# Cross-attention, quantized projection, grouped-query attention and LoRA linear block

A Trainium2 kernel in raw Bass, and a series of changes to it. Each change is traced through the code, then its result is given.

The kernel first runs a 32-head cross-attention in 64 steps of two heads by two batch tiles: a first pass of eight steps, a `Fori` loop and a last pass with `it = LOOPS - 1`. The last pass starts the second layer, whose work is written as named items that each engine takes from lists such as `plan`. In the projections TensorE multiplies float32r operands split into a high and a low part, three products per result, and it accumulates in eight one-bank PSUM tensors. ScalarE copies results out and makes high parts, VectorE makes the low parts, the loop's high parts of the weights, the norms and the residual sums, GpSimd does powers and bias sums, and the sync engine loads data. The engines are ordered only by explicit semaphores, and many buffers and banks serve several purposes in turn.

## The inputs

The reference program's inputs, by name, type and shape:

~~~text
x: float32 [8, 128, 512]
ctx_4096: float32 [8, 128, 512]
mask_BxSxS2_bk0: bool [8, 128, 128]
L0_xattn_position_bias: float32 [32, 128, 128]
L0_xattn_ln_weight: float32 [512]
L0_xattn_w_q: float32 [4096, 512]
L0_xattn_w_k: float32 [4096, 512]
L0_xattn_w_v: float32 [4096, 512]
L0_xattn_w_out: float32 [512, 4096]
L0_ffn_weight: float32 [512, 512]
L1_xattn_Wq: float32 [512, 512]
L1_xattn_Wk: float32 [512, 128]
L1_xattn_Wv: float32 [512, 128]
L1_xattn_Wo: float32 [512, 512]
L1_ffn_lora_A: float32 [8, 16, 512]
L1_ffn_lora_B: float32 [8, 512, 16]
L1_ffn_W: float32 [512, 512]
L1_ffn_bias: float32 [512]
L1_ffn_lora_weights: float32 [8]
~~~

## The kernel

This version passes the check below. Parts that the changes do not touch are left out, as marked.

~~~python
from contextlib import ExitStack
import concourse.bass as bass
from concourse import mybir
F32 = mybir.dt.float32
F32R = mybir.dt.float32r
BF16 = mybir.dt.bfloat16
F16 = mybir.dt.float16
U8 = mybir.dt.uint8
U32 = mybir.dt.uint32
ALU = mybir.AluOpType
ACT = mybir.ActivationFunctionType
AX_X = mybir.AxisListType.X
P = 128
B = 8
TOK = B * P
D = 512
DC = D // P
H0 = 32
GH = 2
G = H0 // GH
PAIRS = B // 2
U = 2 * GH
UC = U * P
STEPS = G * PAIRS
PER_LOOP = 2 * PAIRS
LOOPS = STEPS // PER_LOOP
HALF = TOK // 2
WCOLS = DC * GH * P
EPS = 1e-5
NEG = 1e30
QMAX = 127.0
ROUND = 1.5 * 2.0 ** 23
H1, HD1, KVH = 32, 16, 8
HPC = P // HD1
SCALE1 = float(HD1) ** -0.5
LORA_SCALE = 2.0
TINY = 1e-30
def wait(eng, sem, count):
    if isinstance(count, int) and count <= 0:
        return
    eng.wait_ge(sem, count)
def build_program(nc, x, ctxT, w0, pos_bias, mask, lnw, ffn_w, wq1, wkv1, wo1, lora_a,
                  lora_b, lora_w, w1T, bias1, out):
    with ExitStack() as whole:
        def sem(name):
            return whole.enter_context(nc.semaphore(name))
        def psum(name):
            return whole.enter_context(nc.psum_tensor(name, [P, UC], F32))
        def sb(name, shape, dt, stack=whole):
            return stack.enter_context(nc.sbuf_tensor(name, shape, dt))
# ... lines 51 to 55 left out
        y = sb("y", [P, B, D], F32)
        cT = [sb(f"cT_{n}", [P, DC, TOK], F32R) for n in ("hi", "lo")]
        craw = sb("craw", [P, 2, DC, HALF], F32)
        wscale = sb("wscale", [P, DC], F32)
        winv = sb("winv", [P, DC], F32)
        mhalf = sb("mhalf", [P, B], F32)
        loraw = sb("loraw", [P, 1], F32)
        st1 = [sb(f"st1_{i}", [P, 2, 6], F32) for i in range(3)]
        mv1 = [sb(f"mv1_{i}", [P, 2, 2], F32) for i in range(3)]
        ve1 = [sb(f"ve1_{i}", [P, 2], F32) for i in range(3)]
        rs1 = [sb(f"rs1_{i}", [P, 2], F32) for i in range(3)]
        amax = sb("amax", [P, 2], F32)
        ascale = sb("ascale", [P, 2], F32)
        ainv = sb("ainv", [P, 2], F32)
        wv0 = [sb(f"wv0_{n}", [P, DC, GH * P], F32R) for n in ("hi", "lo")]
        def bank_of(b):
            return banks[3 + b % 3]
        l0 = ExitStack()
        def s0(name, shape, dt):
            return sb(name, shape, dt, l0)
        wv = [wv0, [s0(f"wv1_{n}", [P, DC, GH * P], F32R) for n in ("hi", "lo")]]
        xT = [s0(f"xT_{n}", [P, DC, TOK], F32R) for n in ("hi", "lo")]
        wq = [s0(f"wq_{n}", [P, GH, DC, P], F32R) for n in ("hi", "lo")]
        wk = [s0(f"wk_{n}", [P, GH, DC, P], F32R) for n in ("hi", "lo")]
        wo = [[s0(f"wo{i}_{n}", [P, GH, D], F32R) for n in ("hi", "lo")] for i in range(2)]
        raw = {m: s0(f"raw_{m}", [P, WCOLS], F32) for m in "qkvo"}
        qT = s0("qT", [P, GH, TOK], F32)
        kT = s0("kT", [P, GH, TOK], F32)
        V = s0("V", [P, B, GH * P], F32)
        pb = [s0(f"pb{i}", [P, GH, P], F32) for i in range(2)]
# ... lines 86 to 88 left out
        S = s0("S", [P, 2, GH, P], F32)
        Pr = s0("Pr", [P, U, P], F32)
        PT = s0("PT", [P, UC], F32)
# ... lines 92 to 95 left out
        def tiles4(flat):
            return flat.rearrange("p (b n) -> p b n", b=4)
# ... lines 98 to 104 left out
        rs = s0("rs", [P, B], F32)
        rve = s0("rve", [P, B], F32)
        vn = s0("vn", [P, B], F32)
        mse = s0("mse", [P, B], F32)
        r2 = s0("r2", [P, B], F32)
        w_in = {m: sem(f"w_in_{m}") for m in "qkvo"}
        pb_in = [sem(f"pb_in{i}") for i in range(2)]
        c_in = [sem(f"c_in{i}") for i in range(4)]
        x_in = [sem(f"x_in{i}") for i in range(4)]
        mask_in, lnw_in = sem("mask_in"), sem("lnw_in")
        split = {m: sem(f"split_{m}") for m in "qkvo"}
        w_hi = sem("w_hi")
        hi0, c_hi, c_split = sem("hi0"), sem("c_hi"), sem("c_split")
        half_set, ident0, ident_done = sem("half_set"), sem("ident0"), sem("ident_done")
        mb_done, stat_done, aggr_done, ve_done = sem("mb_done"), sem("stat_done"), sem("aggr_done"), sem("ve_done")
        rs_done, h_done, rve_done, mse_done = sem("rs_done"), sem("h_done"), sem("rve_done"), sem("mse_done")
        r2_done, xn_done, xt_done = sem("r2_done"), sem("xn_done"), sem("xt_done")
        xhi_done, x_split, y_init = sem("xhi_done"), sem("x_split"), sem("y_init")
        q_done, k_done, v_done = sem("q_done"), sem("k_done"), sem("v_done")
        q_out, k_out, v_out = sem("q_out"), sem("k_out"), sem("v_out")
        comb_done, sc_done, biased, maxed = sem("comb_done"), sem("sc_done"), sem("biased"), sem("maxed")
        exp_done, recip_done, rsum_done, normed = sem("exp_done"), sem("recip_done"), sem("rsum_done"), sem("normed")
        t_done, pt_out, pv_done = sem("t_done"), sem("pt_out"), sem("pv_done")
        ahi_done, a_split, o_done, y_added = sem("ahi_done"), sem("a_split"), sem("o_done"), sem("y_added")
        stored = sem("stored")
# ... lines 130 to 162 left out
        M, PTB, OB, SC = banks[0:2], banks[2:4], banks[4:6], banks[6:8]
# ... lines 164 to 175 left out
        m_out = sem("m_out0"), sem("m_out1")
        xq_done, o16_done, x2_done, hB_done, hC_done = (sem("xq_done"), sem("o16_done"), sem("x2_done"), sem("hB_done"),
                                                        sem("hC_done"))
        s1_done, max1_done, exp1_done = sem("s1_done"), sem("max1_done"), sem("exp1_done")
        t1_done, pv1_done, o1_done = sem("t1_done"), sem("pv1_done"), sem("o1_done")
        pt1_out = sem("pt1_out0"), sem("pt1_out1")
        bias_added, x4_done = sem("bias_added"), sem("x4_done")
        MISC = ("ffn_w", "v_transpose", "lora", "ffn_transpose", "ffn_product", "transpose", "q_product", "o_transpose", "wo_product", "w1_product")
        UNITS = 2 * DC
        ALL_UNITS = UNITS * B
        early = [("stats", 0, 0), ("quant", 0), ("ffn_w", 0), ("ffn_w", 1), ("ffn_w", 2), ("ffn_w", 3),
                 ("ffn_transpose", 0), ("ffn_product", 0), ("ffn_product", 1), ("v_transpose", 0), ("v_transpose", 1)]
        early += [("stats", 0, 1), ("norm2", 0)]
        plan = [("transpose", 0, 2), ("transpose", 1, 2), ("lora", 0), ("lora", 1), ("q_product", 0, 0),
                ("q_product", 0, 1), ("scores", 0), ("scores", 1), ("exps", 0)]
        beside = {n: [] for n in range(ALL_UNITS + UNITS)}
        for c in range(DC):
            if c >= 2:
                beside[c] += [("lora", c)]
            beside[c + 3] += [("w1_split", c)]
        for i in range(2):
            beside[i + 1] += [("wo_split", i)]
        for b in range(B):
            for i, item in enumerate([("o_norm", b), ("o_transpose", b), ("wo_product", b), ("stats", b, 2),
                                      ("norm3", b), ("transpose", b, 3), ("w1_product", b)]):
                beside[UNITS * (b + 1) + i] += [item]
        for p in range(1, PAIRS):
            for i, item in ((0, ("stats", p, 0)), (1, ("quant", p)), (3, ("ffn_transpose", p)),
                            (4, ("ffn_product", 2 * p)), (4, ("ffn_product", 2 * p + 1)), (7, ("stats", p, 1)),
                            (8, ("norm2", p)), (9, ("transpose", 2 * p, 2)), (9, ("transpose", 2 * p + 1, 2)),
                            (11, ("q_product", p, 0)), (13, ("q_product", p, 1))):
                beside[2 * UNITS * (p - 1) + i] += [item]
        for n in range(ALL_UNITS + UNITS):
            if n + 2 < ALL_UNITS:
# ... lines 210 to 223 left out
        def left(item):
            k = misc_at[item]
            return m_out[k % 2], k // 2 + 1
        def copied_by_dve(n):
            return n % 4 == 3
        block = whole.enter_context(nc.Block())
        def stat_cols(item):
            return slice(item[1] % 2, item[1] % 2 + 1) if item[2] == 2 else slice(0, 2)
        def is_last(it):
            return isinstance(it, int) and it == LOOPS - 1
        def steps(eng, step):
            for u in range(PER_LOOP):
                step(0, u)
            with eng.Fori(1, LOOPS - 1) as it:
                for u in range(PER_LOOP):
                    step(it, u)
            for u in range(PER_LOOP):
                step(LOOPS - 1, u)
        def qk_task(u):
            s = u % PAIRS
            return s % 2, (1 if s < 2 else 0)
        def c_part(i):
            return slice(2 * (i % 2), 2 * (i % 2) + 2), slice(i // 2 * HALF, (i // 2 + 1) * HALF)
        @block.sync
        def _(sp):
            def load(m, g, count):
                wait(sp, split[m], count)
                src = w0[bass.ds(g * 4 + "qkvo".index(m), 1)].rearrange("a p n -> p (a n)")
                sp.dma_start(raw[m][:, :], src).then_inc(w_in[m], 16)
            def load_x(i):
                sp.dma_start(y[:, 2 * i:2 * i + 2, :], x[2 * i:2 * i + 2].rearrange("b p d -> p b d")).then_inc(x_in[i], 16)
            def load_c(i):
                chunks = slice(2 * (i % 2), 2 * (i % 2) + 2)
                sp.dma_start(craw[:, i // 2, chunks], ctxT[:, i // 2, chunks]).then_inc(c_in[i], 16)
            load_x(0)
            load_x(1)
# ... lines 260 to 279 left out
            sp.dma_start(big_raw, ffn_w).then_inc(ffn_in, 16)
            def group(it, par):
                g = it * 2 + par
                if not is_last(it):
                    load("v", g + 2, g + 2)
                if not (is_last(it) and par == 1):
                    load("q", g + 1, 2 * (g + 1))
                    load("k", g + 1, 2 * (g + 1))
                    load("o", g + 1, g + 1)
                    wait(sp, comb_done, PAIRS * g)
                    sp.dma_start(pb[1 - par][:, :, :],
                                 pos_bias[bass.ds(g + 1, 1)].rearrange("a p h k -> p (a h) k"))\
                        .then_inc(pb_in[1 - par], 16)
# ... lines 293 to 299 left out
            for w, names, landed in ((wq1, "qk", wq1_in), (wo1, "vo", wo1_in)):
                for i, m in enumerate(names):
                    sp.wait_ge(split[m], 2 * G if w is wq1 else G)
                    sp.dma_start(raw[m][:, :].rearrange("p (c n) -> p c n", c=2), w[:, 2 * i:2 * i + 2]).then_inc(landed, 16)
            sp.wait_ge(*left(("ffn_w", DC - 1)))
            sp.dma_start(big_raw, w1T).then_inc(w1_in, 16)
            sp.wait_ge(q_done, STEPS)
            sp.wait_ge(k_done, STEPS)
            sp.dma_start(biasb[:, :], bias1.partition_broadcast(P)).then_inc(bias_in, 16)
            sp.wait_ge(k1_split, 2)
# ... lines 310 to 326 left out
        def _(pool):
# ... lines 328 to 335 left out
            def powers(half):
                tiles = slice(4 * half, 4 * half + 4)
                pool.wait_ge(ve_done, half + 1)
                pool.tensor_tensor(rs[:, tiles], ve[:, tiles], mhalf[:, tiles], ALU.pow).then_inc(rs_done, 1)
                pool.wait_ge(mse_done, half + 1)
                pool.tensor_tensor(r2[:, tiles], mse[:, tiles], mhalf[:, tiles], ALU.pow).then_inc(r2_done, 1)
            def start_y(tiles):
                for b in tiles:
                    pool.wait_ge(h_done, b + 1)
                    pool.tensor_tensor(y[:, b, :], y[:, b, :], hx[b // 4][:, b % 4, :], ALU.add).then_inc(y_init, 1)
            powers(0)
            start_y((0, 1))
            powers(1)
            start_y(range(2, B))
            pool.wait_ge(mb_done, 2)
            def step(it, u):
                t, par, s = it * PER_LOOP + u, u // PAIRS, u % PAIRS
                if s == 0:
                    wait(pool, pb_in[par], 16 * (it + 1))
                wait(pool, biased, t)
                pool.tensor_tensor(comb[:, :, :, :],
                                   pb[par][:, :, :].unsqueeze(1).to_broadcast([P, 2, GH, P]),
                                   mb[:, 2 * s:2 * s + 2, :].unsqueeze(2).to_broadcast([P, 2, GH, P]),
                                   ALU.add).then_inc(comb_done, 1)
            steps(pool, step)
# ... lines 361 to 391 left out
        def _(act):
            def copy(dst, src, done):
                act.activation(dst, src, ACT.Copy).then_inc(done, 1)
            def evac_qk(done, n, bank, dst, h, half, said):
                wait(act, done, n)
                copy(dst[:, h, half * HALF:(half + 1) * HALF], bank[:, :], said)
            def evac_v(n, s):
                wait(act, v_done, n)
                copy(V[:, 2 * s:2 * s + 2, :], pV[:, :].rearrange("p (b n) -> p b n", b=2), v_out)
            def hi_c(i):
                act.wait_ge(c_in[i], 16)
                chunks, cols = c_part(i)
                copy(cT[0][:, chunks, cols], craw[:, i // 2, chunks], c_hi)
            def hi_x(b):
                act.wait_ge(xt_done, b + 1)
                copy(xT[0][:, :, b * P:(b + 1) * P], bank_of(b)[:, :].rearrange("p (c n) -> p c n", c=DC), xhi_done)
            act.wait_ge(w_in["k"], 16)
            copy(flat4(wk[0]), raw["k"][:, :], hi0)
            hi_c(0)
            hi_c(1)
            act.wait_ge(w_in["v"], 16)
            copy(flat3(wv[0][0]), raw["v"][:, :], hi0)
            for b in range(4):
                hi_x(b)
            act.wait_ge(w_in["q"], 16)
            copy(flat4(wq[0]), raw["q"][:, :], hi0)
            evac_qk(k_done, 1, pK, kT, 0, 0, k_out)
            evac_qk(k_done, 2, pK, kT, 1, 0, k_out)
            hi_c(2)
            hi_c(3)
            act.wait_ge(xt_done, 4)
            evac_v(1, 0)
            evac_v(2, 1)
            act.wait_ge(y_init, 4)
            evac_qk(q_done, 1, pQ, qT, 0, 0, q_out)
            evac_qk(q_done, 2, pQ, qT, 1, 0, q_out)
            for b in range(4, B):
                hi_x(b)
            evac_v(3, 2)
            evac_v(4, 3)
            act.wait_ge(w_in["v"], 32)
            copy(flat3(wv[1][0]), raw["v"][:, :], hi0)
            act.wait_ge(w_in["o"], 16)
            copy(flat3(wo[0][0]), raw["o"][:, :], hi0)
            def task(item):
                kind = item[0]
                n = item[1] if len(item) > 1 else 0
                if kind in MISC:
                    k = misc_at[item]
                    m = M[k % 2]
                if kind in ("transpose", "o_transpose"):
                    dst = oT if kind == "o_transpose" else x3T
                    w = slice(0, P)
                    if kind == "transpose" and item[2] == 2:
                        dst, w = x2T, slice((n % 2) * P, (n % 2 + 1) * P)
                    act.wait_ge(m_done, k + 1)
                    copy(dst[0][:, :, w], m[:, :].rearrange("p (c n) -> p c n", c=DC), m_hi)
                elif kind == "q_product":
                    act.wait_ge(m_done, k + 1)
                    c = 2 * item[2]
                    act.activation(q1T[n % 2][0][:, c:c + 2, :], m[:, :].rearrange("p (c n) -> p c n", c=2), ACT.Copy,
                                   scale=SCALE1).then_inc(m_hi, 1)
                elif kind == "ffn_w":
                    act.wait_ge(m_done, k + 1)
                    copy(ffnT[:, n, :], m[:, :], m_out[k % 2])
                elif kind == "v_transpose":
                    act.wait_ge(m_done, k + 1)
                    copy(v1[:, 4 * n:4 * n + 4, :], m[:, :].rearrange("p (b n) -> p b n", b=4), m_out[k % 2])
                elif kind == "wq_split":
                    act.wait_ge(wq1_in, 32)
                    act.wait_ge(q_done, STEPS)
                    copy(wq1s[0][:, 2 * n:2 * n + 2, :], raw["qk"[n]][:, :].rearrange("p (c n) -> p c n", c=2), wq1_hi)
                elif kind == "wo_split":
                    act.wait_ge(wo1_in, 32)
                    act.wait_ge(o_done, STEPS)
                    copy(wo1s[0][:, 2 * n:2 * n + 2, :], raw["vo"[n]][:, :].rearrange("p (c n) -> p c n", c=2), wo1_hi)
                elif kind == "w1_split":
                    act.wait_ge(w1_merged, n + 1)
                    copy(w1s[0][:, n, :], big_raw[:, n, :], w1_hi)
                elif kind == "exps":
                    act.wait_ge(max1_done, n + 1)
                    wait(act, t1_done, n - 1)
                    if n % UNITS == 0:
                        wait(act, o1_done, n // UNITS - 1)
                    for i in range(U):
                        j = n % UNITS * U + i
                        act.activation(Pr1[:, n % 2, i, :], SC[n % 2][:, i * P:(i + 1) * P], ACT.Exp,
                                       bias=nm1[:, n % 2, i:i + 1], accum_out=sum1[:, n // UNITS % 2, j:j + 1])\
                            .then_inc(exp1_done, 1)
                elif kind == "probs_t" and not copied_by_dve(n):
                    act.wait_ge(t1_done, n + 1)
                    wait(act, pv1_done, n - 1)
                    copy(PT1[:, n % 2, :], PTB[n % 2][:, :], pt1_out[n % 2])
            def step(it, u):
# ... lines 486 to 508 left out
                wait(act, pv_done, t + 1)
                copy(aT[0][:, :, :], pA[:, :].rearrange("p (u n) -> p u n", u=U), ahi_done)
                if not (is_last(it) and u >= PAIRS):
                    evac_v(t + 5, s)
                elif s < 2:
                    act.wait_ge(kv_done, s + 1)
                    copy(k1T[0][:, s * HALF:(s + 1) * HALF], pV[:, :], k1_hi)
                elif s == 2:
                    task(("ffn_w", 0))
                    task(("ffn_w", 1))
                    act.wait_ge(wsb_done, 1)
                    copy(wsb[:, :], pV[:, :], wsb_out)
                    task(("wq_split", 0))
                    task(("wq_split", 1))
                else:
                    task(("v_transpose", 0))
                    task(("v_transpose", 1))
            steps(act, step)
            for item in plan:
                task(item)
        @block.tensor
        def _(pe):
            TERMS = [(0, 0), (0, 1), (1, 0)]
            def project(bank, w, acts, h, half, done):
                n = 0
                for a, b in TERMS:
                    for c in range(DC):
                        mm = pe.matmul(bank[:, :], w[a][:, h, c, :], acts[b][:, c, half * HALF:(half + 1) * HALF],
                                       start=(n == 0), stop=(n == 3 * DC - 1))
                        n += 1
                mm.then_inc(done, 1)
            def project_kv(bank, cols, half):
                n = 0
                for a, b in TERMS:
                    for c in range(DC):
                        mm = pe.matmul(bank[:, :], wkv1s[a][:, c, cols], cT[b][:, c, half * HALF:(half + 1) * HALF],
                                       start=(n == 0), stop=(n == 3 * DC - 1))
                        n += 1
                mm.then_inc(kv_done, 1)
            def v_part(par, s, todo):
                for n in todo:
                    i, k = divmod(n, 3 * DC)
                    (a, w), c = TERMS[k // DC], k % DC
                    b = 2 * s + i
                    mm = pe.matmul(pV[:, i * GH * P:(i + 1) * GH * P], cT[a][:, c, b * P:(b + 1) * P],
                                   wv[par][w][:, c, :], start=(k == 0), stop=(k == 3 * DC - 1))
                return mm
            def transpose_x(half):
                for i in range(4):
                    b = 4 * half + i
                    pe.wait_ge(xn_done, b + 1)
                    wait(pe, x_split, b - 2)
                    for c in range(DC):
                        mm = pe.transpose(bank_of(b)[:, c * P:(c + 1) * P], xn[half][:, i, c * P:(c + 1) * P], ident[:, :])
                    mm.then_inc(xt_done, 1)
            def first_v(s):
                wait(pe, v_out, s)
                v_part(0, s, range(6 * DC)).then_inc(v_done, 1)
            pe.wait_ge(ident_done, 1)
            transpose_x(0)
            pe.wait_ge(split["k"], 2)
            pe.wait_ge(c_split, 2)
            project(pK, wk, cT, 0, 0, k_done)
            pe.wait_ge(k_out, 1)
            project(pK, wk, cT, 1, 0, k_done)
            pe.wait_ge(split["v"], 1)
            first_v(0)
            pe.wait_ge(split["q"], 2)
            pe.wait_ge(x_split, 4)
            project(pQ, wq, xT, 0, 0, q_done)
            first_v(1)
            pe.wait_ge(q_out, 1)
            project(pQ, wq, xT, 1, 0, q_done)
            transpose_x(1)
            pe.wait_ge(c_split, 4)
            first_v(2)
            first_v(3)
            def task(item):
                kind = item[0]
                n = item[1] if len(item) > 1 else 0
                if kind in MISC:
                    k = misc_at[item]
                    m = M[k % 2]
                    if k < 2:
                        pe.wait_ge(v1_out, k + 1)
                    wait(pe, m_out[k % 2], k // 2)
                if kind == "ffn_transpose":
                    pe.wait_ge(xq_done, n + 1)
# ... lines 597 to 639 left out
                elif kind == "scores":
                    b, c, hf = n // UNITS, n // 2 % DC, n % 2
                    if n % (2 * UNITS) == 0:
                        pe.wait_ge(*left(("q_product", b // 2, 1)))
                        pe.wait_ge(kd_in[b // 2 % 2], 16 * 2 * KVH * (b // 4 + 1))
                    if n < 2:
# ... lines 646 to 660 left out
                elif kind == "pv":
                    b, c, hf = n // UNITS, n // 2 % DC, n % 2
                    if n % UNITS == 0:
                        pe.wait_ge(*left(("v_transpose", 1)))
                        wait(pe, o1_done, b - 1)
                    pe.wait_ge(pt1_out[n % 2], n // 2 + 1)
# ... lines 667 to 688 left out
                            mm = pe.matmul(m[:, :], src[a][:, c, :], w1[w][:, c, :], start=(j == 0), stop=(j == 3 * DC - 1))
                            j += 1
                    mm.then_inc(m_done, 1)
            def step(it, u):
                t, par, s = it * PER_LOOP + u, u // PAIRS, u % PAIRS
                g = it * 2 + par
                last = is_last(it)
                n = min(t + 2, STEPS) if isinstance(t, int) else t + 2
                wait(pe, q_out, n)
                wait(pe, k_out, n)
                wait(pe, biased, t)
                if isinstance(it, int) and t == 0:
                    pe.wait_ge(x_split, B)
                for i in range(U):
                    b, h = 2 * s + i // GH, i % GH
                    mm = pe.matmul(pS[:, i * P:(i + 1) * P], qT[:, h, b * P:(b + 1) * P],
                                   kT[:, h, b * P:(b + 1) * P], start=True, stop=True)
                mm.then_inc(sc_done, 1)
                if not (last and u >= PER_LOOP - 2):
                    h, half = qk_task(u)
                    if s >= 2:
                        wait(pe, split["q"], 2 * (g + 1) + h + 1)
                        wait(pe, split["k"], 2 * (g + 1) + h + 1)
                    project(pQ, wq, xT, h, half, q_done)
                    project(pK, wk, cT, h, half, k_done)
                elif s == 2:
                    pe.wait_ge(q_out, STEPS)
                    pe.wait_ge(k_out, STEPS)
                    for i in range(2):
                        project_kv(banks[i], slice(P, 2 * P), i)
                else:
                    for c in (2, 3):
                        task(("ffn_w", c))
                    task(("ffn_transpose", 0))
                wait(pe, normed, t + 1)
                for i in range(U):
# ... lines 725 to 727 left out
                if has_v:
                    if s == 0:
                        wait(pe, split["v"], g + 2)
                    wait(pe, v_out, t + 4)
                    v_part(1 - par, s, range(8))
# ... lines 733 to 748 left out
                    project_kv(pV, slice(0, P), s)
                elif s == 2:
                    task(("ffn_w", 0))
                    task(("ffn_w", 1))
                    pe.wait_ge(k1_split, 2)
                    pe.wait_ge(pchain, 1)
                    pe.wait_ge(diag_done, DC)
                    for c in range(DC):
                        mm = pe.matmul(pV[:, c * P:(c + 1) * P], ones[:, :], wsdiag[:, c * P:(c + 1) * P],
                                       start=True, stop=True)
                    mm.then_inc(wsb_done, 1)
                else:
                    for item in (("ffn_product", 0), ("ffn_product", 1), ("v_transpose", 0), ("v_transpose", 1)):
                        task(item)
                if s == 0:
                    wait(pe, split["o"], g + 1)
                wait(pe, a_split, t + 1)
                wait(pe, y_added, 2 * t)
                for i in range(2):
                    n = 0
                    for a, w in TERMS:
                        for h in range(GH):
                            mm = pe.matmul(pY[i][:, :], aT[a][:, i * GH + h, :], wo[par][w][:, h, :],
                                           start=(n == 0), stop=(n == 3 * GH - 1))
                            n += 1
                mm.then_inc(o_done, 1)
            steps(pe, step)
            for item in plan:
                task(item)
        @block.vector
        def _(dve):
            def sub_hi(dst, src, hi, done, n=1):
                dve.tensor_tensor(dst, src, hi.bitcast(F32), ALU.subtract).then_inc(done, n)
            def lo_c(i):
                dve.wait_ge(c_hi, i + 1)
                chunks, cols = c_part(i)
                sub_hi(cT[1][:, chunks, cols], craw[:, i // 2, chunks], cT[0][:, chunks, cols], c_split)
            def stats(half):
                for b in range(4 * half, 4 * half + 4):
                    if b % 2 == 0:
                        dve.wait_ge(x_in[b // 2], 16)
                    dve.bn_stats(st6[:, b, :], y[:, b, :]).then_inc(stat_done, 1)
                for b in range(4 * half, 4 * half + 4):
                    dve.wait_ge(stat_done, b + 1)
                    dve.bn_aggr(mv[:, b, :], st6[:, b, :]).then_inc(aggr_done, 1)
                tiles = slice(4 * half, 4 * half + 4)
                dve.wait_ge(aggr_done, 4 * half + 4)
                dve.tensor_scalar(ve[:, tiles], mv[:, tiles, 1], EPS, None, ALU.add).then_inc(ve_done, 1)
                dve.wait_ge(ve_done, half + 1)
                dve.reciprocal(rve[:, tiles], ve[:, tiles]).then_inc(rve_done, 1)
                dve.wait_ge(rve_done, 2 * half + 1)
                dve.tensor_tensor(vn[:, tiles], mv[:, tiles, 1], rve[:, tiles], ALU.mult).then_inc(rve_done, 1)
                dve.wait_ge(rve_done, 2 * half + 2)
                dve.tensor_scalar(mse[:, tiles], vn[:, tiles], EPS, None, ALU.add).then_inc(mse_done, 1)
            def layernorm(half):
                dve.wait_ge(rs_done, half + 1)
                for b in range(4 * half, 4 * half + 4):
                    dve.tensor_scalar(hx[half][:, b % 4, :], y[:, b, :], mv[:, b, 0:1], rs[:, b:b + 1],
                                      ALU.subtract, ALU.mult).then_inc(h_done, 1)
            def rmsnorm(half):
                dve.wait_ge(r2_done, half + 1)
                dve.wait_ge(lnw_in, 16)
                for b in range(4 * half, 4 * half + 4):
                    dve.wait_ge(h_done, b + 1)
                    dve.scalar_tensor_tensor(xn[half][:, b % 4, :], hx[half][:, b % 4, :], r2[:, b:b + 1], lnwb,
                                             ALU.mult, ALU.mult).then_inc(xn_done, 1)
            def lo_x(half):
                for b in range(4 * half, 4 * half + 4):
                    dve.wait_ge(xhi_done, b + 1)
                    sub_hi(xT[1][:, :, b * P:(b + 1) * P], bank_of(b)[:, :].rearrange("p (c n) -> p c n", c=DC),
                           xT[0][:, :, b * P:(b + 1) * P], x_split)
            stats(0)
            dve.wait_ge(hi0, 1)
            sub_hi(flat4(wk[1]), raw["k"][:, :], flat4(wk[0]), split["k"], 2)
            layernorm(0)
            rmsnorm(0)
            lo_c(0)
            lo_c(1)
            stats(1)
            dve.wait_ge(hi0, 2)
            sub_hi(flat3(wv[0][1]), raw["v"][:, :], flat3(wv[0][0]), split["v"])
            lo_x(0)
            dve.wait_ge(c_split, 2)
            layernorm(1)
            dve.wait_ge(hi0, 3)
            sub_hi(flat4(wq[1]), raw["q"][:, :], flat4(wq[0]), split["q"], 2)
            lo_c(2)
            lo_c(3)
            dve.wait_ge(c_split, 4)
            rmsnorm(1)
            dve.wait_ge(mask_in, 16)
            dve.tensor_reduce(seen[:, :], mask8[:, :, :], AX_X, ALU.max).then_inc(mb_done, 1)
            dve.tensor_scalar(mb[:, :, :], mask8[:, :, :], NEG, -NEG, ALU.mult, ALU.add).then_inc(mb_done, 1)
            lo_x(1)
            def split_more():
                dve.wait_ge(hi0, 4)
                sub_hi(flat3(wv[1][1]), raw["v"][:, :], flat3(wv[1][0]), split["v"])
                dve.wait_ge(hi0, 5)
                sub_hi(flat3(wo[0][1]), raw["o"][:, :], flat3(wo[0][0]), split["o"])
            def round_ffn():
                dve.wait_ge(ffn_in, 16)
# ... lines 850 to 858 left out
                dve.wait_ge(wq_chain, 2 + DC)
                dve.tensor_scalar(big_raw, big_raw, ROUND, None, ALU.subtract).then_inc(wmax_done, 1)
            def add_y(o_count, s, i):
                wait(dve, o_done, o_count)
                b = 2 * s + i
                dve.tensor_tensor(y[:, b, :], pY[i][:, :], y[:, b, :], ALU.add).then_inc(y_added, 1)
            links = [0]
            def link(ins):
                links[0] += 1
                ins.then_inc(chain, 1)
                dve.wait_ge(chain, links[0])
            his = [0]
            def quant_end(p):
                for i in range(2):
                    dve.tensor_scalar(hA[:, i, :], hA[:, i, :], ainv[:, i:i + 1], ROUND, ALU.mult, ALU.add)\
                        .then_inc(chain, 1)
                links[0] += 2
                dve.wait_ge(chain, links[0])
                dve.tensor_scalar(xq[:, :, :], hA[:, :, :], ROUND, None, ALU.subtract).then_inc(xq_done, 1)
            def task(item):
                kind = item[0]
                n = item[1] if len(item) > 1 else 0
# ... lines 881 to 883 left out
                if kind == "stats":
# ... lines 885 to 900 left out
                    cols = stat_cols(item)
                    dve.tensor_scalar(ve1[w][:, cols], mv1[w][:, cols, 1], EPS, None, ALU.add).then_inc(ve1_done, 1)
                elif kind in ("quant", "norm2", "norm3"):
                    w = ("quant", "norm2", "norm3").index(kind)
                    before = {"quant": ("stats", n, 0), "norm2": ("stats", n, 1), "norm3": ("stats", n, 2)}[kind]
                    dve.wait_ge(rs1_done, 1 + stats_order.index(before))
                    for b in ((n,) if w == 2 else (2 * n, 2 * n + 1)):
                        h = (hA[:, b % 2, :], hB[:, b % 2, :], hC[:, :])[w]
                        dve.tensor_scalar(h, y[:, b, :], mv1[w][:, b % 2, 0:1], rs1[w][:, b % 2:b % 2 + 1],
                                          ALU.subtract, ALU.mult).then_inc((chain, hB_done, hC_done)[w], 1)
                    if kind == "quant":
                        links[0] += 2
# ... lines 913 to 954 left out
                elif kind == "q_product":
# ... lines 956 to 959 left out
                    dve.scalar_tensor_tensor(q[1][:, c:c + 2, :], m[:, :].rearrange("p (c n) -> p c n", c=2), SCALE1,
                                             q[0][:, c:c + 2, :].bitcast(F32), ALU.mult, ALU.subtract).then_inc(m_out[k % 2], 1)
                elif kind == "scores":
                    dve.wait_ge(s1_done, n + 1)
# ... lines 964 to 986 left out
            def step(it, u):
# ... lines 988 to 1003 left out
                if last and par == 1 and s == 2:
                    dve.wait_ge(q_done, STEPS)
                    dve.wait_ge(k_done, STEPS)
                    task(("quant", 0))
                if last and par == 1 and s == 3:
# ... lines 1009 to 1027 left out
                def split_whole(m, dst, count, hi_count):
                    wait(dve, w_in[m], 16 * count)
                    dve.tensor_copy(flat3(dst[0]), raw[m][:, :]).then_inc(w_hi, 1)
                    wait(dve, w_hi, hi_count)
                    sub_hi(flat3(dst[1]), raw[m][:, :], flat3(dst[0]), split[m])
# ... lines 1033 to 1035 left out
                if s in (1, 2) and not (last and par == 1):
                    h = s - 1
                    wait(dve, q_done, t + 2)
                    wait(dve, k_done, t + 2)
                    for m, w in (("q", wq), ("k", wk)):
                        wait(dve, w_in[m], 16 * (g + 2))
                        dve.tensor_copy(w[0][:, h].rearrange("p c n -> p (c n)"),
                                        raw[m][:, h * D:(h + 1) * D]).then_inc(w_hi, 1)
                    base = (6 * g if not last else 6 * g - 1) + (1 if h == 0 else 3)
                    for j, (m, w) in enumerate((("q", wq), ("k", wk))):
                        wait(dve, w_hi, base + j + 1)
                        sub_hi(w[1][:, h].rearrange("p c n -> p (c n)"), raw[m][:, h * D:(h + 1) * D],
                               w[0][:, h].rearrange("p c n -> p (c n)"), split[m])
                if s == 3 and not (last and par == 1):
                    wait(dve, o_done, t - 3)
                    split_whole("o", wo[1 - par], g + 2, (6 * g if not last else 6 * g - 1) + 6)
                wait(dve, ahi_done, t + 1)
                sub_hi(aT[1][:, :, :], pA[:, :].rearrange("p (u n) -> p u n", u=U), aT[0][:, :, :], a_split)
                if isinstance(t, int) and t == 4:
                    round_ffn()
                if last and par == 1 and s < 2:
                    dve.wait_ge(k1_hi, s + 1)
                    half = slice(s * HALF, (s + 1) * HALF)
                    sub_hi(k1T[1][:, half], pV[:, :], k1T[0][:, half], k1_split)
                if last and par == 1 and s == 1:
                    task(("stats", 0, 0))
                if last and par == 1 and s == 2:
                    task(("wq_split", 0))
                    task(("wq_split", 1))
            steps(dve, step)
            task(("ffn_product", 0))
            task(("ffn_product", 1))
            task(("stats", 0, 1))
            task(("norm2", 0))
            for i in range(2):
                add_y(STEPS, PAIRS - 1, i)
            for item in plan:
                task(item)
def flat3(w):
    return w[:, :, :].rearrange("p a n -> p (a n)")
def flat4(w):
    return w[:, :, :, :].rearrange("p a b n -> p (a b n)")
def kernel(**inputs):
    import numpy as np
    import concourse.bacc as bacc
    from concourse.bass_utils import run_bass_kernel_spmd
    a = {k: np.asarray(v) for k, v in inputs.items()}
    def by_head(w):
        return w.reshape(G, GH, P, DC, P).transpose(0, 4, 1, 3, 2).reshape(G, P, WCOLS)
    wv = a["L0_xattn_w_v"].reshape(G, GH * P, DC, P).transpose(0, 3, 2, 1).reshape(G, P, WCOLS)
    wo = a["L0_xattn_w_out"].reshape(D, G, GH, P).transpose(1, 3, 2, 0).reshape(G, P, WCOLS)
    def rows(w):
        return w.reshape(DC, P, -1).transpose(1, 0, 2)
# ... lines 1089 to 1108 left out
    for name, v in arrays.items():
        v = np.ascontiguousarray(v)
        sent[f"in_{name}"] = v
        aps.append(nc.dram_tensor(f"in_{name}", v.shape, mybir.dt.from_np(v.dtype), kind="ExternalInput").ap())
    aps.append(nc.dram_tensor("out_x", (B, P, D), F32, kind="ExternalOutput").ap())
# ... lines 1114 to 1117 left out
~~~

## The check

Each version is built for the chip and then run in the instruction-level simulator with its race detector on. The run must end, and the outputs must be finite and agree with the reference within bounds. A version can fail by a data race (a PSUM bank conflict among them), a semaphore race, a deadlock, NaN or inf, wrong values, a read of memory that it has not written, or a refusal by the build. The simulator fills memory that was never written with NaN and refuses most reads of bytes that still belong to an earlier tile.

## Change 1, to the kernel above

This one passes the check and is taken as given; a later change starts from it.

~~~diff
--- before.py
+++ after.py
@@ -69,7 +69,7 @@
         ainv = sb("ainv", [P, 2], F32)
         wv0 = [sb(f"wv0_{n}", [P, DC, GH * P], F32R) for n in ("hi", "lo")]
         def bank_of(b):
-            return banks[3 + b % 3]
+            return banks[3 + b % 4]
         l0 = ExitStack()
         def s0(name, shape, dt):
             return sb(name, shape, dt, l0)
@@ -114,7 +114,7 @@
         mask_in, lnw_in = sem("mask_in"), sem("lnw_in")
         split = {m: sem(f"split_{m}") for m in "qkvo"}
         w_hi = sem("w_hi")
-        hi0, c_hi, c_split = sem("hi0"), sem("c_hi"), sem("c_split")
+        hi0, c_hi, c_split, c_split1 = sem("hi0"), sem("c_hi"), sem("c_split"), sem("c_split1")
         half_set, ident0, ident_done = sem("half_set"), sem("ident0"), sem("ident_done")
         mb_done, stat_done, aggr_done, ve_done = sem("mb_done"), sem("stat_done"), sem("aggr_done"), sem("ve_done")
         rs_done, h_done, rve_done, mse_done = sem("rs_done"), sem("h_done"), sem("rve_done"), sem("mse_done")
@@ -345,6 +345,11 @@
                     pool.tensor_tensor(y[:, b, :], y[:, b, :], hx[b // 4][:, b % 4, :], ALU.add).then_inc(y_init, 1)
             powers(0)
             start_y((0, 1))
+            for i in (2, 3):
+                pool.wait_ge(c_hi, i + 1)
+                chunks, cols = c_part(i)
+                pool.tensor_tensor(cT[1][:, chunks, cols], craw[:, i // 2, chunks], cT[0][:, chunks, cols].bitcast(F32),
+                                   ALU.subtract).then_inc(c_split1, 1)
             powers(1)
             start_y(range(2, B))
             pool.wait_ge(mb_done, 2)
@@ -415,10 +420,10 @@
                 hi_x(b)
             act.wait_ge(w_in["q"], 16)
             copy(flat4(wq[0]), raw["q"][:, :], hi0)
-            evac_qk(k_done, 1, pK, kT, 0, 0, k_out)
-            evac_qk(k_done, 2, pK, kT, 1, 0, k_out)
             hi_c(2)
             hi_c(3)
+            evac_qk(k_done, 1, pK, kT, 0, 0, k_out)
+            evac_qk(k_done, 2, pY[1], kT, 1, 0, k_out)
             act.wait_ge(xt_done, 4)
             evac_v(1, 0)
             evac_v(2, 1)
@@ -557,7 +562,7 @@
                 for i in range(4):
                     b = 4 * half + i
                     pe.wait_ge(xn_done, b + 1)
-                    wait(pe, x_split, b - 2)
+                    wait(pe, x_split, b - 3)
                     for c in range(DC):
                         mm = pe.transpose(bank_of(b)[:, c * P:(c + 1) * P], xn[half][:, i, c * P:(c + 1) * P], ident[:, :])
                     mm.then_inc(xt_done, 1)
@@ -566,11 +571,15 @@
                 v_part(0, s, range(6 * DC)).then_inc(v_done, 1)
             pe.wait_ge(ident_done, 1)
             transpose_x(0)
-            pe.wait_ge(split["k"], 2)
-            pe.wait_ge(c_split, 2)
-            project(pK, wk, cT, 0, 0, k_done)
-            pe.wait_ge(k_out, 1)
-            project(pK, wk, cT, 1, 0, k_done)
+            n = 0
+            for (a, b), ready in (((0, 0), ((hi0, 1), (c_hi, 2))), ((1, 0), ((split["k"], 2),)), ((0, 1), ((c_split, 2),))):
+                for r in ready:
+                    pe.wait_ge(*r)
+                for c in range(DC):
+                    mm = pe.matmul(pK[:, :], wk[a][:, 0, c, :], cT[b][:, c, 0:HALF], start=(n == 0), stop=(n == 3 * DC - 1))
+                    n += 1
+            mm.then_inc(k_done, 1)
+            project(pY[1], wk, cT, 1, 0, k_done)
             pe.wait_ge(split["v"], 1)
             first_v(0)
             pe.wait_ge(split["q"], 2)
@@ -579,9 +588,9 @@
             first_v(1)
             pe.wait_ge(q_out, 1)
             project(pQ, wq, xT, 1, 0, q_done)
+            pe.wait_ge(c_split1, 2)
+            first_v(2)
             transpose_x(1)
-            pe.wait_ge(c_split, 4)
-            first_v(2)
             first_v(3)
             def task(item):
                 kind = item[0]
@@ -698,12 +707,14 @@
                 wait(pe, k_out, n)
                 wait(pe, biased, t)
                 if isinstance(it, int) and t == 0:
-                    pe.wait_ge(x_split, B)
+                    pe.wait_ge(x_split, 5)
                 for i in range(U):
                     b, h = 2 * s + i // GH, i % GH
                     mm = pe.matmul(pS[:, i * P:(i + 1) * P], qT[:, h, b * P:(b + 1) * P],
                                    kT[:, h, b * P:(b + 1) * P], start=True, stop=True)
                 mm.then_inc(sc_done, 1)
+                if isinstance(it, int) and t == 0:
+                    pe.wait_ge(x_split, B)
                 if not (last and u >= PER_LOOP - 2):
                     h, half = qk_task(u)
                     if s >= 2:
@@ -824,17 +835,15 @@
             rmsnorm(0)
             lo_c(0)
             lo_c(1)
-            stats(1)
             dve.wait_ge(hi0, 2)
             sub_hi(flat3(wv[0][1]), raw["v"][:, :], flat3(wv[0][0]), split["v"])
             lo_x(0)
+            dve.wait_ge(hi0, 3)
+            sub_hi(flat4(wq[1]), raw["q"][:, :], flat4(wq[0]), split["q"], 2)
+            stats(1)
             dve.wait_ge(c_split, 2)
             layernorm(1)
-            dve.wait_ge(hi0, 3)
-            sub_hi(flat4(wq[1]), raw["q"][:, :], flat4(wq[0]), split["q"], 2)
-            lo_c(2)
-            lo_c(3)
-            dve.wait_ge(c_split, 4)
+            dve.wait_ge(c_split1, 2)
             rmsnorm(1)
             dve.wait_ge(mask_in, 16)
             dve.tensor_reduce(seen[:, :], mask8[:, :, :], AX_X, ALU.max).then_inc(mb_done, 1)
~~~

## Change 2, to the kernel above

This one passes the check and is taken as given; a later change starts from it.

~~~diff
--- before.py
+++ after.py
@@ -185,13 +185,11 @@
         ALL_UNITS = UNITS * B
         early = [("stats", 0, 0), ("quant", 0), ("ffn_w", 0), ("ffn_w", 1), ("ffn_w", 2), ("ffn_w", 3),
                  ("ffn_transpose", 0), ("ffn_product", 0), ("ffn_product", 1), ("v_transpose", 0), ("v_transpose", 1)]
-        early += [("stats", 0, 1), ("norm2", 0)]
-        plan = [("transpose", 0, 2), ("transpose", 1, 2), ("lora", 0), ("lora", 1), ("q_product", 0, 0),
-                ("q_product", 0, 1), ("scores", 0), ("scores", 1), ("exps", 0)]
+        plan = [("wq_split", 0), ("wq_split", 1), ("stats", 0, 1), ("norm2", 0), ("transpose", 0, 2), ("transpose", 1, 2),
+                ("q_product", 0, 0), ("q_product", 0, 1), ("scores", 0), ("scores", 1), ("exps", 0)]
         beside = {n: [] for n in range(ALL_UNITS + UNITS)}
         for c in range(DC):
-            if c >= 2:
-                beside[c] += [("lora", c)]
+            beside[c + 2] += [("lora", c)]
             beside[c + 3] += [("w1_split", c)]
         for i in range(2):
             beside[i + 1] += [("wo_split", i)]
@@ -518,8 +516,6 @@
                     task(("ffn_w", 1))
                     act.wait_ge(wsb_done, 1)
                     copy(wsb[:, :], pV[:, :], wsb_out)
-                    task(("wq_split", 0))
-                    task(("wq_split", 1))
                 else:
                     task(("v_transpose", 0))
                     task(("v_transpose", 1))
@@ -758,7 +754,7 @@
                                        start=True, stop=True)
                     mm.then_inc(wsb_done, 1)
                 else:
-                    for item in (("ffn_product", 0), ("ffn_product", 1), ("v_transpose", 0), ("v_transpose", 1)):
+                    for item in early[-4:]:
                         task(item)
                 if s == 0:
                     wait(pe, split["o"], g + 1)
@@ -1059,14 +1055,9 @@
                     sub_hi(k1T[1][:, half], pV[:, :], k1T[0][:, half], k1_split)
                 if last and par == 1 and s == 1:
                     task(("stats", 0, 0))
-                if last and par == 1 and s == 2:
-                    task(("wq_split", 0))
-                    task(("wq_split", 1))
             steps(dve, step)
             task(("ffn_product", 0))
             task(("ffn_product", 1))
-            task(("stats", 0, 1))
-            task(("norm2", 0))
             for i in range(2):
                 add_y(STEPS, PAIRS - 1, i)
             for item in plan:
~~~

## Change 3, on top of change 2

~~~diff
--- before.py
+++ after.py
@@ -516,6 +516,8 @@
                     task(("ffn_w", 1))
                     act.wait_ge(wsb_done, 1)
                     copy(wsb[:, :], pV[:, :], wsb_out)
+                    task(("wq_split", 0))
+                    task(("wq_split", 1))
                 else:
                     task(("v_transpose", 0))
                     task(("v_transpose", 1))
~~~

The change adds the two `wq_split` task calls to ScalarE's last-loop `step` at `s == 2`, while `plan` also lists them. Two things are to be checked: whether each count of `wq1_hi` that VectorE waits for stands for the copy whose result it reads, and whether every ScalarE write of `wq1s[0]` is ordered against the reads by VectorE and TensorE.

Each `wq_split` call on ScalarE makes one copy into `wq1s[0]` and one increment of `wq1_hi`. ScalarE now makes four: items 0 and 1 at t = 62 bring the count to 1 and 2, and items 0 and 1 of `plan` bring it to 3 and 4. In the version it starts from only two increments exist, so VectorE's two `wq_split` items, which run once each from `plan`, ask for no more than 2. Those counts now stand for the copies of step 62, not for the last copies.

The copies from `plan` write the same chunks of `wq1s[0]` again. Their waits, `act.wait_ge(wq1_in, 32)` and `act.wait_ge(q_done, STEPS)`, were both passed at t = 62. VectorE's subtraction for item 0, in lines left out, reads chunks 0 and 1 behind a count of no more than 2, and nothing puts ScalarE's second write before or after that read. The `q_product` matmuls come later in `plan`, so this pair is met first.

Both copies take the same bytes of `raw["q"]`, so a chip's numbers would not change, but the read and the write are unordered: a data race.

Verdict: it fails with a data race.

Result: the version failed with a data race.

~~~text
RaceCondition: Single-core race (core 0)
READ(l1_wq_hi) without proper synchronization with prior op WRITE(l1_wq_hi) which is Activation instruction #608, but this READ is only synchronized with Activation instructions through #605.
Prior Instruction I-987 : ACT Activation wait:S[q_done]>=64 out=[dt.float32r@l1_wq_hi_set:[[2048, 128], [1, 1024]]] in=[dt.float32@raw_q_set:[[1024, 128], [1, 1024]], 0, 1, 0] func=ActivationFunctionType.Copy  update:S[wq1_hi]++1
Current Instruction I-6336 : DVE TensorTensor wait:S[wq1_hi]>=1 out=[dt.float32r@l1_wq_lo_set:[[2048, 128], [1, 1024]]] in=[dt.float32@raw_q_set:[[1024, 128], [1, 1024]], dt.float32@l1_wq_hi_set:[[2048, 128], [1, 1024]]] op=AluOpType.subtract  update:S[wq1_split]++1
~~~

## Change 4, to the kernel above

~~~diff
--- before.py
+++ after.py
@@ -114,7 +114,7 @@
         mask_in, lnw_in = sem("mask_in"), sem("lnw_in")
         split = {m: sem(f"split_{m}") for m in "qkvo"}
         w_hi = sem("w_hi")
-        hi0, c_hi, c_split = sem("hi0"), sem("c_hi"), sem("c_split")
+        hi0, c_hi, c_split, c_split1 = sem("hi0"), sem("c_hi"), sem("c_split"), sem("c_split1")
         half_set, ident0, ident_done = sem("half_set"), sem("ident0"), sem("ident_done")
         mb_done, stat_done, aggr_done, ve_done = sem("mb_done"), sem("stat_done"), sem("aggr_done"), sem("ve_done")
         rs_done, h_done, rve_done, mse_done = sem("rs_done"), sem("h_done"), sem("rve_done"), sem("mse_done")
@@ -345,6 +345,11 @@
                     pool.tensor_tensor(y[:, b, :], y[:, b, :], hx[b // 4][:, b % 4, :], ALU.add).then_inc(y_init, 1)
             powers(0)
             start_y((0, 1))
+            for i in (2, 3):
+                pool.wait_ge(c_hi, i + 1)
+                chunks, cols = c_part(i)
+                pool.tensor_tensor(cT[1][:, chunks, cols], craw[:, i // 2, chunks], cT[0][:, chunks, cols].bitcast(F32),
+                                   ALU.subtract).then_inc(c_split1, 1)
             powers(1)
             start_y(range(2, B))
             pool.wait_ge(mb_done, 2)
~~~

The change adds a semaphore `c_split1` and a GpSimd loop that subtracts `cT[0]` from `craw` into `cT[1]` for parts 2 and 3, with VectorE's `lo_c` calls kept. Two things are to be checked: whether GpSimd's reads of `craw` end before those bytes are reused, and whether all writes of `cT[1]` are ordered against each other and against TensorE's reads.

The loop reads `craw[:, 1]` and stands on GpSimd's queue ahead of `powers(1)`, whose `pow` brings `rs_done` to 2. The Trainium skill, page "GPSIMD Engine Reference", states that a core starts an instruction after its share of the one before, and that an instruction completes when all eight cores have read and written. So `rs_done` at 2 follows both subtractions. VectorE's `layernorm(1)` waits for it, and `lo_c(2)` and `lo_c(3)` come behind. Those calls read the same half of `craw`, and the kernel already orders every reuse after them, so GpSimd's reads end in time.

The waits close no circle: `c_hi` 3 and 4 follow ScalarE's evacuation at `k_done` 2, whose matmuls need `split["k"]`, `c_split` 2 and `x_split` 1, all issued by VectorE ahead of `layernorm(1)`.

For `cT[1]` the same chain puts GpSimd's writes before VectorE's, and both store the same difference. TensorE first reads the second half in `first_v(2)`, behind `pe.wait_ge(c_split, 4)`, which only VectorE's later writes complete. No line waits on `c_split1`.

Verdict: it passes the check.

Result: the version passed the check.

## Change 5, on top of change 1

~~~diff
--- before.py
+++ after.py
@@ -707,7 +707,7 @@
                 wait(pe, k_out, n)
                 wait(pe, biased, t)
                 if isinstance(it, int) and t == 0:
-                    pe.wait_ge(x_split, 5)
+                    pe.wait_ge(x_split, B)
                 for i in range(U):
                     b, h = 2 * s + i // GH, i % GH
                     mm = pe.matmul(pS[:, i * P:(i + 1) * P], qT[:, h, b * P:(b + 1) * P],
~~~

The change raises TensorE's wait before the first layer-0 scores from `x_split` at 5 to `x_split` at `B`, with the later wait on the same count kept. Two things are to be checked: whether the bank of `pS` has been read out when those scores are written, and whether `lo_x(1)` can bring `x_split` to `B` without anything that follows those scores.

`x_split` is incremented only by `lo_x`, once per tile, eight times in all. A count of `B` = 8 therefore means that all eight subtractions out of `bank_of(b)` are complete. Each of them waited for `xhi_done` at `b + 1`, so ScalarE's copies out of those banks are complete too. `wait(pe, k_out, n)` with n = 2 stands just above and covers the evacuation of `pY[1]`. Whichever of `banks[3]` to `banks[6]` lies behind `pS`, no transposed tile is still being read when the scores are written.

`lo_x(1)` stands on VectorE ahead of `steps(dve, step)` and waits for `xhi_done` 5 to 8. ScalarE's `hi_x(4)` to `hi_x(7)` stand ahead of `steps(act, step)` and need `xt_done` 5 to 8. TensorE's `transpose_x(1)` gives those ahead of its own steps. It waits for `xn_done` and for `x_split` at `b - 3`, which is 1 to 4 and comes from `lo_x(0)`.

No wait on this path names `sc_done` or any other count that the first scores produce. `x_split` reaches 8, and the kept wait after the scores is already met.

Verdict: it passes the check.

Result: the version passed the check.
